# A change to a kernel

A Trainium2 kernel in raw Bass. Each change is traced through the code before it is run; then its result is given, and at the end why.

## The inputs

From the reference program:

~~~python
kernel_name = 'mk_conv_preact_d2_conv_nchw512_9ce20b'
~~~

The reference program's inputs, by name, type and shape:

~~~text
x: float32 [8, 512, 128, 128]
L0_conv_Wa: float32 [64, 64]
L0_conv_ba: float32 [64]
L0_conv_Wb: float32 [64, 64]
L0_conv_bb: float32 [64]
L0_conv_Wv: float32 [64, 64]
L0_conv_bv: float32 [64]
L1_conv_bias: float32 [512]
L1_conv_up_filter: float32 [12]
L1_conv_down_filter: float32 [12]
~~~

## The kernel

This version passes the check below. Parts that the changes do not touch are left out, as marked.

~~~python
import concourse.bass as bass
from concourse import mybir
from contextlib import ExitStack
B, C, H, W = 8, 512, 128, 128
P = 128
HEAD = 64
HPU = P // HEAD
UNITS = B * C // P
CPB = C // P
GROUP = C // 32
NG = P // GROUP
EPS = 1e-5
WB = 4
NBLK = W // WB
BS = WB * H
RING = 4
XCH = 16
IMG = 8
NBAT = P // IMG
YRING = 4
# ... lines 21 to 24 left out
UP = 2 * H + 10
# ... lines 26 to 30 left out
DR = 5
SLOPE, CLAMP = 0.2, 256.0
# ... lines 33 to 40 stand in the diff
    x_ch = x.rearrange("b (u c) h w -> (b u) c (h w)", c=P)
    x_row = x.rearrange("b (u c) h w -> (b u) h c w", c=P)
    out_row = out.rearrange("b (u c) h w -> (b u) h c w", c=P)
    ctx = ExitStack()
    with ctx:
        def sb(name, shape, dt=fp32):
            return ctx.enter_context(nc.sbuf_tensor(name, shape, dt))
        def pb(name, shape, dt=fp32):
            return ctx.enter_context(nc.psum_tensor(name, shape, dt))
        def sem(name):
            return ctx.enter_context(nc.semaphore(name))
        xc = sb("xc", [P, H * W])
        xh = sb("xh", [P, P, W])
        xc_wh = xc[:, :].rearrange("c (h w) -> c w h", w=W)
        xh_wc = xh[:, :, :].rearrange("h c w -> h w c")
# ... lines 56 to 62 stand in the diff
        ba_diag = sb("ba_diag", [P, P])
        bb_col = sb("bb_col", [P, 1])
        bv_col = sb("bv_col", [P, 1])
        bv_row = sb("bv_row", [1, P])
        bv_row4 = sb("bv_row4", [1, WB, P], bf16)
# ... lines 68 to 82 left out
        wbs = sb("wbs", [P, P])
        wvs = sb("wvs", [P, P])
        wvh = sb("wvh", [P, P], bf16)
# ... lines 86 to 94 stand in the diff
        bexp = sb("bexp", [P, RING])
        alpha = sb("alpha", [P, RING])
        sblk = sb("sblk", [P, RING])
        srun = sb("srun", [P, 1])
        rsum = sb("rsum", [P, 1])
        mrun = sb("mrun", [P, P])
# ... lines 101 to 105 left out
        xb_ = [sb(f"xb{i}", [P, WB, P], bf16) for i in range(2)]
        ev_ = pe_
        tmax = [sb(f"tmax{i}", [P, WB, HPU], bf16) for i in range(2)]
        tspr = [sb(f"tspr{i}", [P, WB, HPU, HEAD], bf16) for i in range(2)]
        rinv = [sb(f"rinv{i}", [P, WB, HPU]) for i in range(2)]
        yr_2 = [t[0:RR, :, :].rearrange("p a b -> p (a b)").bitcast(fp16).rearrange("p (t u) -> p t u", t=2) for t in xb_]
# ... lines 112 to 117 stand in the diff
        nmr1 = sb("nmr1", [P, 2])
        xn = sb("xn", [P, IMG, W])
# ... lines 120 to 122 left out
        yb = sb("yb", [P, YRING, 2, UP])
        yc = sb("yc", [P, 2, 2, REM, IMG])
        yr = sb("yr", [RR, 2, UP])
        yrb = sb("yrb", [RR, 2, REM, IMG])
# ... lines 127 to 132 stand in the diff
        xlate_wc = xlate.rearrange("p c w -> p w c")
        xhb = [xn[:, i * WB:(i + 1) * WB, :] for i in range(2)]
# ... lines 135 to 138 left out
        tiny = ps[:, 5, :]
# ... lines 140 to 146 left out
        n0_ps = ps[:, 6, 0:3]
        n1_ps = ps[:, 6, UP:UP + 2]
        o_ps = ps[:, 7, :]
        last_ps = [o_ps, dz_ps[1]]
        zr_ps = dz_ps[0]
# ... lines 152 to 157 left out
        s_xc = [sem(f"xc_pieces_loaded_{i}") for i in range(2)]
# ... lines 159 to 165 left out
        s_small = sem("vector_small_steps")
# ... lines 167 to 196 left out
        s_zz = sem("z_in_psum")
        s_zn = sem("z_sums_inverted")
# ... lines 199 to 204 stand in the diff
        s_sq1 = sem("norm1_sqrt_ready")
        s_sm1 = sem("norm1_small_steps")
# ... lines 207 to 226 left out
        s_r1 = sem("norm1_scales_ready")
# ... lines 228 to 231 left out
        ZCREDIT = 4
# ... lines 233 to 239 left out
        XCREDIT = 2
        SCREDIT = 2
        GROUPS = NG
# ... lines 243 to 246 left out
        def wait_alone(eng, semaphore, value):
            eng.wait_ge(semaphore, value)
            eng.sem_inc(s_alone, 1)
        def steps(eng, n, unroll, step, tail=1, head=0):
# ... lines 251 to 258 left out
        def _(sp):
            def load_xc(u, piece, par):
                n = H * W // XCH
                sp.dma_start(xc[:, bass.ts(piece, n)], x_ch[u, :, bass.ts(piece, n)]).then_inc(s_xc[par], 16)
            def load_xh(u, j, par):
                sp.dma_start(xh[:, bass.ts(j, IMG), :], x_row[u, :, bass.ts(j, IMG), :]).then_inc(s_xh[par], 16)
            last = (NBAT - 1) * IMG
# ... lines 266 to 283 left out
            for h in range(HPU):
# ... lines 285 to 288 left out
                sp.dma_start(bb_col[d, :], bb_.rearrange("(n a) -> n a", a=1)).then_inc(s_par, 16)
                sp.dma_start(bv_col[d, :], bv.rearrange("(n a) -> n a", a=1)).then_inc(s_par, 16)
# ... lines 291 to 293 left out
            sp.wait_ge(s_cst, 1)
            low, high = slice(0, HEAD), slice(HEAD, P)
            for k in (low, high):
                sp.dma_start(up_a[k, :, :], up_2[low, :, 0:UH]).then_inc(s_pack, 16)
                sp.dma_start(up_b[k, :, :], up_2[high, :, H:UP]).then_inc(s_pack, 16)
# ... lines 299 to 304 left out
            def unit(u, more):
                if more:
                    wait_alone(sp, s_xv, NBLK * (u + 1))
                    for i in range(2):
                        load_xc(u + 1, i, i)
                def swap_rows(n, par, half, step):
                    i = slice(half * HALF, (half + 1) * HALF)
                    hi, lo = t1[high, par, 0, i, 0:2 * P], t1[low, par, 1, i, 0:2 * P]
                    to, source = ((swap_t1[half], hi), (hi, lo), (lo, swap_t1[half]))[step]
                    if step:
                        wait_alone(sp, s_swt[half], SWAP * n + 16 * step)
                    sp.dma_start(to, source).then_inc(s_swt[half], 16)
                def batch(j, par, before, after):
                    g = NBAT * u + j
                    n = NSWT * u + j
                    if before(1):
# ... lines 321 to 328 stand in the diff
                        wait_alone(sp, s_st[par], 16 * (NBAT // 2 * u + j // 2))
                        if more:
                            load_xh(u + 1, j - 2, par)
                    if after(1):
                        wait_alone(sp, s_th, IMG * (g + 1) + HALF)
                        swap_rows(n, 1 - par, 0, 0)
                    if after(1):
                        wait_alone(sp, s_t1, IMG * (g + 1) + HALF)
                        swap_rows(n, 1 - par, 0, 1)
                        swap_rows(n, 1 - par, 0, 2)
                    if before(1):
                        wait_alone(sp, s_o, 2 * g + OCREDIT)
                        sp.dma_start(out_row[u, :, bass.ts(j - 1, IMG), :], xh[:, bass.ts(j - 1, IMG), :]).then_inc(s_st[1 - par], 16)
                    if after(1):
                        wait_alone(sp, s_th, IMG * (g + 2))
                        swap_rows(n, 1 - par, 1, 0)
                def store_last(half):
                    c, stored = last_half[half]
                    wait_alone(sp, s_o, 2 * NBAT * (u + 1) - 1 + half + OCREDIT)
                    sp.dma_start(out_row[u, :, c, :], xh[:, c, :]).then_inc(stored, 16)
                steps(sp, NBAT, 2, batch, 2)
                wait_alone(sp, s_st[0], 16 * (NBAT // 2 * (u + 1)))
# ... lines 351 to 354 left out
                wait_alone(sp, s_st[1], 16 * (NBAT // 2 * (u + 1)))
                if more:
                    load_last(u + 1, 0)
                wait_alone(sp, s_sl, 16 * (u + 1))
# ... lines 359 to 364 left out
        def _(pool):
# ... lines 366 to 410 left out
            def add_z(u, k, par):
                wait_alone(pool, s_zs, NBLK * u + k + 1 + ZCREDIT)
                xv = xh_wc[:, bass.ts(k, WB), :]
                nc.gpsimd.tensor_tensor(xv, xv, zs_[par][:].rearrange("p w h m -> p w (h m)"), ALU.add).then_inc(s_x1, 1)
            pool.sem_inc(s_x1, XCREDIT)
            pool.sem_inc(s_yq, YRING // 2)
            def clip_image(g, i, par):
# ... lines 418 to 420 left out
                if i % 2:
                    wait_alone(pool, s_yc, IMG * g + i + 1)
                    nc.gpsimd.tensor_copy(yc[:, par, :, :, i - 1:i + 1].rearrange("p c q i -> p i c q"),
                                          yb[:, (i - 1) % YRING:i % YRING + 1, :, 2 * P:UP]).then_inc(s_yq, 1)
            def remainder_high(g, par):
                v = yr[:, par, :]
                wait_alone(pool, s_yl, g + 1)
                nc.gpsimd.tensor_scalar(v, v, CLAMP, -CLAMP, ALU.min, ALU.max).then_inc(s_yrc, 1)
                wait_alone(pool, s_yrc, 4 * g + 1)
                nc.gpsimd.tensor_copy(yr_2[par][:, 0, :], v[:, 0:2 * P]).then_inc(s_yrc, 1)
            def remainder_low(g, par):
# ... lines 432 to 435 left out
                nc.gpsimd.tensor_tensor(yrb[:, par, :, :], v[:, 2 * P:UP].unsqueeze(2).to_broadcast([RR, REM, IMG]),
                                        own[:].unsqueeze(1).to_broadcast([RR, REM, IMG]), ALU.mult).then_inc(s_yrc, 1)
            def norm_low(par, q):
                c = slice(q * IMG // 4, (q + 1) * IMG // 4)
                return nc.gpsimd.tensor_tensor(xn_2[:, par, 1, c, :], xn[:, c, :], xn_2[:, par, 0, c, :], ALU.subtract)
            def norm_low_half(g, par, h):
                wait_alone(pool, s_xnh, 2 * g + h + 1)
                wait_alone(pool, s_xs, 2 * g + h + 1)
                norm_low(par, 2 * h)
                norm_low(par, 2 * h + 1).then_inc(s_xn, 1)
# ... lines 446 to 448 left out
            def first_batches(u):
                g = NBAT * u + 1
                wait_alone(pool, s_r1, GROUPS * u + 1)
                wait_alone(pool, s_xn, 2 * g)
                for h in range(2):
# ... lines 454 to 462 stand in the diff
                    if i == IMG - 1 and after(1):
                        keep_rows(g + 1, 1 - par)
                    clip_image(g, i, par)
                    if i == 1:
                        remainder_high(g, par)
# ... lines 468 to 470 left out
                    if after(2) and i >= now:
# ... lines 472 to 475 left out
                        last = norm_low(par, 2 * h + q)
                        if not before(1):
                            last = norm_low(par, 2 * h + 1)
                        if q or not before(1):
                            last.then_inc(s_xn, 1)
            with pool.Fori(0, UNITS) as u:
                for i in range(2):
                    wait_alone(pool, s_xh[i], 16 * (NBAT // 2 - 1) * (u + 1))
# ... lines 484 to 489 left out
                    spread(u, par, par)
                with pool.Fori(1, NBLK // 2) as k:
# ... lines 492 to 499 stand in the diff
        def _(act):
            act.sem_inc(s_y, YCREDIT)
            act.sem_inc(s_al, ACREDIT)
            def sqrt0(n):
                act.wait_ge(s_var0, n + 1)
                act.activation(t0, v0, ACT.Sqrt, bias=eps).then_inc(s_sq0, 1)
            def gather_c(k, r):
                act.activation(xcb[r].rearrange("p (w h) -> p w h", w=WB), xc_wh[:, bass.ts(k, WB), :],
                               ACT.Copy).then_inc(s_xcb, 1)
            def gather_first(u, k):
                for q in range(2):
                    act.wait_ge(s_xc[q], 16 * XCH // 2 * (u + 1))
                gather_c(k, k)
            def exp_block(u, k, r):
                now, last = slice(r, r + 1), slice((r - 1) % RING, (r - 1) % RING + 1)
                act.wait_ge(s_nm, NBLK * u + k + 1)
                act.activation(alpha[:, now], nrun[:, last], ACT.Exp, scale=-1.0,
                               bias=nrun[:, now]).then_inc(s_al, 1)
                act.activation(pe_[r % 2][:, :], b_ps[r], ACT.Exp, bias=bexp[:, now],
                               accum_out=sblk[:, now]).then_inc(s_p, 1)
# ... lines 520 to 522 left out
            def unit(u, more):
# ... lines 524 to 555 left out
                def norm(j, gr, h):
                    c = slice(h * HALF, (h + 1) * HALF)
                    act.wait_ge(s_xn, 2 * (NBAT * u + j - 1) + h + 1)
                    act.activation(xn[:, c, :], xh[:, bass.ds(j * IMG + h * HALF, HALF), :], ACT.Identity,
                                   scale=r1[:, gr:gr + 1], bias=nmr1[:, gr:gr + 1]).then_inc(s_xs, 1)
                def xn_high(j, par, gr, h):
                    c = slice(h * HALF, (h + 1) * HALF)
                    act.activation(xn_2[:, par, 0, c, :], xh[:, bass.ds(j * IMG + h * HALF, HALF), :], ACT.Identity,
                                   scale=r1[:, gr:gr + 1], bias=nmr1[:, gr:gr + 1]).then_inc(s_xnh, 1)
                def down_high(g, p):
                    act.wait_ge(s_dz, PAIRS * g + p + 1 + ONE)
                    act.activation(z1[:, p // 2, 0, p % 2 * 2:p % 2 * 2 + 2, :, :].rearrange("p r c h -> p (r c h)"),
                                   dz_ps[p % 2], ACT.Copy).then_inc(s_zh, 1)
                def remainder_high(g, bank):
                    act.wait_ge(s_zrp, g + 1 + ONE)
                    act.activation(zr[:, 0, :], bank[0:RR, 0:H], ACT.Copy).then_inc(s_zrh, 1)
                def batch(j, par, before, after):
                    g = NBAT * u + j
                    c0 = (u % CPB) * P + j * IMG
                    for i in range(IMG):
# ... lines 576 to 581 left out
                        act.activation(yb[:, i % YRING, :, :], y_ps[i % 2], ACT.Identity, scale=UPGAIN * GAIN,
                                       bias=bias_b[:, bass.ds(c0 + i, 1)]).then_inc(s_y, 1)
                        if after(1) and late:
                            t1_high(g + 1, i, 1 - par, 6)
                        if i == 0:
                            act.wait_ge(s_yrp, g + 1)
                            act.activation(yr[:, par, :], o_ps[0:RR, 0:UP], ACT.Identity, scale=UPGAIN * GAIN,
                                           bias=bias_r[:, bass.ds((u % CPB) * NBAT + j, 1)]).then_inc(s_yr, 1)
                        if i == 1 and before(1):
                            down_high(g - 1, 3)
                            remainder_high(g - 1, o_ps)
# ... lines 593 to 599 stand in the diff
                        now = 4 if first else LAG
                        if i == now and after(2) and par == 0:
                            act.wait_ge(s_r1, GROUPS * u + j // 2 + 2)
                        if now <= i < now + 4 and after(2):
                            if (i - now) % 2:
                                xn_high(j + 2, par, 1, (i - now) // 2)
                            else:
                                norm(j + 2, 1, (i - now) // 2)
# ... lines 608 to 615 stand in the diff
                xn_high(1, 1, 0, 0)
                for i in range(IMG):
                    t1_high(NBAT * u, i, 0, i)
# ... lines 619 to 628 stand in the diff
            for k in range(RING):
                gather_first(0, k)
            for k in range(RING):
# ... lines 632 to 636 left out
        def _(dve):
            def c_stats(k):
                return nc.vector.bn_stats(stc[:, bass.ds(k, 1), :].rearrange("p a b -> p (a b)"), xc[:, bass.ts(k, 512)])
            dve.sem_inc(s_z1, DCREDIT)
            dve.sem_inc(s_o, OCREDIT)
            dve.sem_inc(s_zs, ZCREDIT)
            dve.sem_inc(s_zr, ONE)
            dve.sem_inc(s_ma, SCREDIT)
            dve.sem_inc(s_sm1, SMALL1)
            n_par = 4 + 6 * HPU + REM
            dve.wait_ge(s_par, 16 * n_par)
# ... lines 648 to 654 stand in the diff
            nc.vector.memset(xbart[:], 0.0)
            nc.vector.tensor_scalar(bias_b[:], bias_b[:], GAIN, None, ALU.mult)
            nc.vector.tensor_scalar(bias_r[:], bias_r[:], GAIN, None, ALU.mult)
            for w in range(WB):
# ... lines 659 to 662 left out
            for k in range(TAPS):
                dve.wait_ge(s_cst_dve, k + 1)
                nc.vector.scalar_tensor_tensor(up_t[:], yflat[:, k * UP:(k + 1) * UP], f_up[:, k:k + 1], up_t[:],
                                               ALU.mult, ALU.add)
                nc.vector.scalar_tensor_tensor(dn_t[:], tflat[:, k * DB:(k + 1) * DB], f_dn[:, k:k + 1], dn_t[:],
                                               ALU.mult, ALU.add)
                o = TAPS * DB + k * IMG * DR
                nc.vector.scalar_tensor_tensor(dn_r[:].rearrange("p i q -> p (i q)"), tflat[0:RR, o:o + IMG * DR],
                                               f_dn[0:RR, k:k + 1], dn_r[:].rearrange("p i q -> p (i q)"),
                                               ALU.mult, ALU.add).then_inc(s_cst_dve, 1)
# ... lines 673 to 688 left out
            for i in range(2):
                dve.wait_ge(s_xc[i], 16 * XCH // 2)
            with dve.Fori(0, NBLK) as k:
                c_stats(k)
            def link(ins, done):
# ... lines 694 to 720 stand in the diff
                dve.wait_ge(s_m, bb + 1 + MCREDIT)
                dve.wait_ge(s_al, bb + 1 + ACREDIT)
                dve.wait_ge(s_ma, bb + SCREDIT)
                nc.vector.tensor_scalar(srun[:], srun[:], alpha[:, now], sblk[:, now], ALU.mult, ALU.add)
                nc.vector.scalar_tensor_tensor(mrun[:], mrun[:], alpha[:, now], m_ps[r % 2],
                                               ALU.mult, ALU.add).then_inc(s_ma, 1)
# ... lines 727 to 729 left out
            def max_block(u, k, r, before):
                bb = NBLK * u + k
                now, last = slice(r, r + 1), slice((r - 1) % RING, (r - 1) % RING + 1)
# ... lines 733 to 737 left out
                nc.vector.tensor_scalar(nrun[:, now], nblk[:, r % 2:r % 2 + 1], bbs[:, 0:1], nrun[:, last],
                                        ALU.subtract, ALU.min).then_inc(s_nblk, 1)
                dve.wait_ge(s_nblk, 2 * bb + 2)
                nc.vector.tensor_scalar(bexp[:, now], nrun[:, now], bbs[:, 0:1], None, ALU.add).then_inc(s_nm, 1)
                if before(1):
                    copy_t(bb - 1, (r - 1) % 2)
                if before(3):
# ... lines 745 to 753 stand in the diff
                base = N_NORM0 + N_SMALL * u
                def value_max(k, par):
# ... lines 756 to 761 left out
                steps(dve, NBLK, RING, max_b, head=RING)
# ... lines 763 to 769 left out
                nc.vector.tensor_scalar(xbar[:], mrun[:], rsum[:], None, ALU.mult).then_inc(s_xbar, 1)
                dve.wait_ge(s_xbp, u + 1)
                for h in range(HPU):
                    d = slice(h * HEAD, (h + 1) * HEAD)
                    last = nc.vector.tensor_scalar(xbart[d, d], tiny[d, d], r0[d, :], nmr0[d, :], ALU.mult, ALU.add)
                last.then_inc(s_xbt, 1)
                dve.wait_ge(s_gp, u + 1)
                nc.vector.tensor_tensor(gaug[:, :, 0:HEAD], tiny[:, P:2 * P].rearrange("p (h m) -> p h m", h=HPU),
                                        ba_diag[:].rearrange("p (h m) -> p h m", h=HPU), ALU.add).then_inc(s_g, 1)
                def norm_z(k, par):
                    bb = NBLK * u + k
                    dve.wait_ge(s_x1, bb + 1)
# ... lines 782 to 786 left out
                    nc.vector.tensor_tensor(zs_[par][:], zv, rinv[par][:].unsqueeze(3).to_broadcast([P, WB, HPU, HEAD]),
                                            ALU.mult).then_inc(s_zs, 1)
                def block_stats(k):
                    for gr, st in enumerate((stc, stg)):
                        last = nc.vector.bn_stats(st[:, bass.ds(k, 1), :].rearrange("p a b -> p (a b)"),
                                                  xh[:, gr * GROUP:(gr + 1) * GROUP, bass.ts(k, WB)])
                    return last
                def max_v(k, r, before, after):
                    par = r % 2
                    if before(1):
                        value_max(k, par)
                    if before(2):
# ... lines 799 to 840 stand in the diff
                        wait_alone(dve, s_sm1, e + 2)
                        nc.vector.tensor_scalar(v1[:, 1:2], nm1[:, 1, 0:1], nm1[:, 1, 0:1], nm1[:, 1, 1:2],
                                                       ALU.mult, ALU.add).then_inc(s_sm1, 1)
                    if step == 1:
                        wait_alone(dve, s_sm1, e + 3)
                        nc.vector.tensor_scalar(v1[:, 1:2], v1[:, 1:2], 0.0, -1.0, ALU.min, ALU.mult).then_inc(s_var1, 1)
                def next_scales(q):
                    e = SMALL1 * ((GROUPS - 1) * u + q)
                    dve.wait_ge(s_sq1, GROUPS * u + q + 1)
                    nc.vector.reciprocal(r1[:, 1:2], v1[:, 1:2]).then_inc(s_sm1, 1)
                    wait_alone(dve, s_sm1, e + 4)
                    nc.vector.tensor_tensor(nmr1[:, 1:2], nm1[:, 1, 0:1], r1[:, 1:2], ALU.mult).then_inc(s_sm1, 1)
                    wait_alone(dve, s_sm1, e + 5)
                    dve.sem_inc(s_r1, 1)
                def norm(h):
                    nc.vector.tensor_scalar(xn[:, h * HALF:(h + 1) * HALF, :], xh[:, h * HALF:(h + 1) * HALF, :], nm1[:, 0, 0:1],
                                            r1[:, 0:1], ALU.add, ALU.mult).then_inc(s_xs, 1)
                def norm_low(h):
                    dve.wait_ge(s_xnh, 2 * NBAT * u + h + 1)
                    dve.wait_ge(s_xs, 2 * NBAT * u + h + 1)
                    c = slice(h * HALF, (h + 1) * HALF)
                    nc.vector.tensor_tensor(xn_2[:, 0, 1, c, :], xn[:, c, :], xn_2[:, 0, 0, c, :],
                                            ALU.subtract).then_inc(s_xn, 1)
                def t1_low(g, i, par, bank, read=None):
                    dve.wait_ge(s_th, IMG * g + i + 1)
                    if read:
                        read()
                    nc.vector.tensor_tensor(t1[:, par, 1, i, :], ps[:, bank, 0:UP], t1[:, par, 0, i, :],
                                            ALU.subtract).then_inc(s_t1, 1)
# ... lines 870 to 875 left out
                    nc.vector.tensor_tensor(zr[:, 1, :], bank[0:RR, 0:H], zr[:, 0, :], ALU.subtract).then_inc(s_zr, 1)
                def add_out(g, j, half, bank):
# ... lines 878 to 886 stand in the diff
                    dve.wait_ge(s_yr, g + 1)
                    v = yr[:, par, :]
                    nc.vector.scalar_tensor_tensor(v, v, SLOPE, v, ALU.mult, ALU.max).then_inc(s_yl, 1)
                def batch(j, par, before, after):
                    g = NBAT * u + j
                    for i in range(IMG):
# ... lines 893 to 911 stand in the diff
                            down_low(g - 1, 3)
# ... lines 913 to 924 stand in the diff
                            group_stats(j // 2 + 2, i // 2 - 1 if first else (i + 1) // 3)
                        if group and i == 0:
# ... lines 927 to 943 stand in the diff
                    max_first(u + 1, 0)
                down_low(g, 3)
                remainder_low(g, zr_ps)
                if more:
                    max_first(u + 1, 1)
                for half in range(2):
                    add_out(g, NBAT - 1, half, last_ps[half])
                if more:
                    for k in range(2, RING):
# ... lines 953 to 957 left out
        def _(pe):
            def mm(o, l, r, start, stop=True, share=False):
                return nc.tensor.matmul(o, l, r, start=start, stop=stop, skip_group_check=share)
# ... lines 961 to 969 left out
            def keep_busy(n):
                for _ in range(n):
                    mm(ps[:, 7, 0:UP], up_2[:, 0, 0:P], up_2[:, 0, :], True)
            pe.sem_inc(s_zrp, ONE)
            pe.sem_inc(s_dz, ONE)
# ... lines 975 to 978 left out
            def norm0_bias(n):
                pe.wait_ge(s_nm0, n + 1)
                mm(n0_ps[:, 2:3], wb2[:], nm0, True).then_inc(s_bvp, 1)
# ... lines 982 to 984 left out
            def sum_block(bb, par):
# ... lines 986 to 988 left out
                for w in range(WB):
                    last = mm(m_ps[par], pt_[par][:, w * H:(w + 1) * H], xhb[par][:, w, :], w == 0, w == WB - 1)
                last.then_inc(s_m, 1)
            def attend_block(u, k, r, before, after):
# ... lines 993 to 998 left out
                for w in range(WB):
                    last = nc.tensor.transpose(pt_ps[par][:, w * H:(w + 1) * H], pe_[par][:, w * H:(w + 1) * H],
# ... lines 1001 to 1004 left out
            def unit(u, more):
                def v_t(k, par):
                    pe.wait_ge(s_xb, NBLK * u + k + 1)
                    mm(vt_ps[par], ones_row[:], bv_row4[:].rearrange("a w n -> a (w n)"), True)
                    for w in range(WB):
                        last = mm(vt_ps[par][:, w * P:(w + 1) * P], xb_[par][:, w, :], wvh[:], False, True,
# ... lines 1011 to 1015 left out
                def subtract_max(k, par):
                    pe.wait_ge(s_ts, NBLK * u + k + 1)
                    for w in range(WB):
                        last = mm(v_ps[par][:, w * H:(w + 1) * H],
                                  tspr[par][:, w, :, :].rearrange("p h m -> p (h m)"), nident[:], False,
                                  True, share=True)
                    last.then_inc(s_v, 1)
# ... lines 1023 to 1029 left out
                nc.tensor.transpose(tiny[:, 0:P], xbar[:], ident[:]).then_inc(s_xbp, 1)
                pe.wait_ge(s_xbt, u + 1)
                mm(tiny[:, P:2 * P], xbart[:], wa2[:], True).then_inc(s_gp, 1)
                def z(k, par):
                    pe.wait_ge(s_e, NBLK * u + k + 1)
                    pe.wait_ge(s_zs, NBLK * u + k - 2 + 1 + ZCREDIT)
                    for w in range(WB):
                        last = mm(z_ps[par][:, w, 0:HPU * (HEAD + 1)], ev_[par][:, w * H:(w + 1) * H],
                                  gaug[:].rearrange("p h m -> p (h m)"), True)
                    last.then_inc(s_zz, 1)
                def values(k, r, before, after):
# ... lines 1041 to 1046 left out
                        subtract_max(k, par)
                    if after(2):
# ... lines 1049 to 1057 stand in the diff
                        pe.wait_ge(s_xn, 2 * g + i // HALF + 1)
                    mm3(ps[:, i, 0:UP], xn_2[:, 0, 0, i, :], xn_2[:, 0, 1, i, :], up_2[:, 0, :], up_2[:, 1, :],
                        True).then_inc(s_s1, 1)
                def up_rows(g, i, par, first=None):
                    if i % HALF == 0:
                        pe.wait_ge(s_xn, 2 * g + i // HALF + 1)
                    if i:
                        pe.wait_ge(s_t1, IMG * g + i)
                    if first:
                        first()
                    mm3(s1_ps[:, 0:UP], xn_2[:, par, 0, i, :], xn_2[:, par, 1, i, :], up_2[:, 0, :], up_2[:, 1, :],
                        True).then_inc(s_s1, 1)
                def up_columns(g, i, par, swapped=None):
# ... lines 1071 to 1073 left out
                    for c in range(2):
                        v = slice(c * P, (c + 1) * P)
                        a, b = (t1[:, par, t, i, v] for t in range(2))
                        if swapped is None:
                            last = mm3(y_ps[i % 2][:, c, :], a, b, up_2[:, 0, :], up_2[:, 1, :], True)
                        else:
                            last = mm4(y_ps[i % 2][:, c, :], a, b, True)
                    last.then_inc(s_yp, 1)
# ... lines 1082 to 1084 left out
                def down_rows(g, i, par):
# ... lines 1086 to 1094 left out
                    if r:
                        pe.wait_ge(s_yrc, 4 * (g + 1))
                        for c in range(2):
# ... lines 1098 to 1100 left out
                            last = mm3(o, yr_2[par][:, 0, v], yr_2[par][:, 1, v], dr_2[:, 0, q, :], dr_2[:, 1, q, :], False)
                        last.then_inc(s_dz, 1)
# ... lines 1103 to 1116 left out
                def remainder_columns(g, par, bank):
                    pe.wait_ge(s_yq, PAIRS * (g + 1) + YRING // 2)
                    down(bank[0:RR, 0:H], yc[:, par, 0, :, :].rearrange("p q i -> p (q i)"),
# ... lines 1120 to 1128 stand in the diff
                        first = not before(1)
                        if first and i == 0:
                            pe.wait_ge(s_t1, IMG * g + 2)
                            up_columns(g, i, par)
                        if i == 0:
# ... lines 1134 to 1141 stand in the diff
                            down_rows(g, i - LAG, par)
                        elif before(1):
# ... lines 1144 to 1147 left out
                        if before(1):
# ... lines 1149 to 1151 left out
                            if i in (2, 4):
                                half = i // 4
                                pe.wait_ge(s_z1, 4 * (g - 1) + 2 * half + 2 + DCREDIT)
                                pe.wait_ge(s_zr, g + ONE)
                                pe.wait_ge(s_o, 2 * (g - 1) + half + OCREDIT)
# ... lines 1157 to 1165 stand in the diff
                steps(pe, NBAT, 2, batch, 2)
                g = NBAT * (u + 1) - 1
                if more:
# ... lines 1169 to 1175 left out
                if more:
# ... lines 1177 to 1224 left out
~~~

## The check

Each version is built for the chip and then run in the instruction-level simulator with its race detector on. The run must end, and the outputs must be finite and agree with the reference within bounds. A version can fail by a data race, a semaphore race, a deadlock, NaN or inf, wrong values, a read of memory that it has not written, or a refusal by the build. The simulator fills memory that was never written with NaN and refuses most reads of bytes that still belong to an earlier tile. The race detector takes semaphore waits and drains, with what follows from them, as order. Queue order serves between TensorE's matmuls and transposes, except in the row-tile case below; on another engine it does not order a compute instruction's write after an earlier compute instruction's read, whatever the distance. It also counts as data races, when nothing orders them, two engines on one PSUM bank and 32-partition quadrant, reads included; two matmuls from different row tiles of one tiling mode into one bank and quadrant; and two Pool instructions in which different Q7 cores both read or both write the same 16 partitions, the cores being counted from each operand's start partition. A wait on an engine's compute instruction covers its earlier compute instructions. Most reads of SBUF or PSUM bytes last written under another tensor's name are refused, padding included.

## Change 1, to the kernel above

~~~diff
--- before.py
+++ after.py
@@ -33,8 +33,9 @@
 GAIN = 2.0 ** 0.5
 UPGAIN = 4.0
 BIG = 3.0e38
-N_NORM0 = 8
-N_SMALL = N_NORM0 + 6
+N_NORM0 = 6
+N_SMALL = N_NORM0 + 8
+EARLY = 24
 def attention_then_filters(nc, x, WaT, ba, WbT, bb_, WvT, bv, bias, fup, fdn, out):
     fp32, bf16, fp16 = mybir.dt.float32, mybir.dt.bfloat16, mybir.dt.float16
     ALU, ACT, AX = mybir.AluOpType, mybir.ActivationFunctionType, mybir.AxisListType
@@ -56,7 +57,8 @@
         ident = sb("ident", [P, P])
         nident = sb("nident", [P, P], bf16)
         avg_c = sb("avg_c", [P, P])
-        avg_p = sb("avg_p", [P, P])
+        avg_a = sb("avg_a", [P, P])
+        avg_b = sb("avg_b", [P, P])
         wa2 = sb("wa2", [P, P])
         wb2 = sb("wb2", [P, P])
         wv2 = sb("wv2", [P, P])
@@ -86,9 +88,9 @@
         bvs = sb("bvs", [P, 1])
         bbs = sb("bbs", [P, 1])
         stc = sb("stc", [P, NBLK, 6])
-        stg = sb("stg", [P, NBLK, 6])
         mvc = sb("mvc", [P, 2])
         sc = sb("sc", [P, 12])
+        exp_at = sc[:, 7:8]
         nm0, ne0, r0, nmr0, v0, t0, eps = (sc[:, i:i + 1] for i in range(7))
         nblk = sb("nblk", [P, 2])
         nrun = sb("nrun", [P, RING])
@@ -112,6 +114,7 @@
         zs_ = [t[:, :].rearrange("p (w h m) -> p w h m", w=WB, h=HPU) for t in pt_]
         sth = sb("sth", [P, 4, 6])
         mvh = sb("mvh", [P, 2, 2])
+        mva = sb("mva", [P, 2, 2])
         nm1 = sb("nm1", [P, 2, 2])
         v1 = sb("v1", [P, 2])
         r1 = sb("r1", [P, 2])
@@ -127,6 +130,7 @@
         z1 = sb("z1", [P, 2, 2, HALF, 2, H], fp16)
         zr = sb("zr", [RR, 2, H], fp16)
         swap_t1 = [pe_[h][0:HEAD, :].bitcast(fp16).rearrange("p (i u) -> p i u", i=HALF) for h in range(2)]
+        stg = yb[:, 0, :, :].rearrange("p c u -> p (c u)")[:, 0:NBLK * 6].rearrange("p (k s) -> p k s", s=6)
         xcb_all = t1[:, 0, :, :, :].rearrange("p t i u -> p (t i u)").bitcast(fp32)
         xcb = [xcb_all[:, i * BS:(i + 1) * BS] for i in range(RING)]
         xlate = xn_2[:, :, :, :, :].rearrange("p a t i w -> p (a t i w)").bitcast(fp32).rearrange("p (c w) -> p c w", w=W)
@@ -199,6 +203,7 @@
         s_zs = sem("z_normalised")
         s_x1 = sem("x1_written")
         s_st1 = sem("norm1_group_stats")
+        s_gna = sem("norm1_early_stats_ready")
         s_gn1 = sem("norm1_stats_ready")
         s_gn1p = sem("norm1_averaged")
         s_var1 = sem("norm1_variance_ready")
@@ -321,8 +326,11 @@
                         wait_alone(sp, s_t1, IMG * (g + 1))
                         swap_rows(n - 1, par, 1, 1)
                         swap_rows(n - 1, par, 1, 2)
-                    if before(1) and after(1) and more:
+                    if before(1) and after(2) and more:
                         load_xc(u + 1, j + 1, 1 - par)
+                    if not after(3) and after(2) and more:
+                        wait_alone(sp, s_xc[par], 16 * (XCH // 2 * (u + 2) - 1))
+                        load_xc(u + 1, j + 2, par)
                     if not after(1) and more:
                         load_copy(u + 1)
                     if before(2):
@@ -454,9 +462,9 @@
                     c = slice(h * HALF, (h + 1) * HALF)
                     nc.gpsimd.tensor_scalar(xn[:, c, :], xh[:, IMG + h * HALF:IMG + (h + 1) * HALF, :], nm1[:, 0, 0:1],
                                             r1[:, 0:1], ALU.add, ALU.mult).then_inc(s_xs, 1)
-                for h in range(2):
-                    norm_low_half(g, 1, h)
+                norm_low_half(g, 1, 0)
                 keep_rows(NBAT * u, 0)
+                norm_low_half(g, 1, 1)
             def clip_batch(u, j, par, before, after):
                 g = NBAT * u + j
                 for i in range(IMG):
@@ -492,8 +500,7 @@
                     for par in range(2):
                         spread(u, 2 * k + par, par)
                         add_z(u, 2 * k + par - 2, par)
-                for par in range(2):
-                    add_z(u, NBLK - 2 + par, par)
+                add_z(u, NBLK - 2, 0)
                 first_batches(u)
                 steps(pool, NBAT, 2, lambda j, par, before, after: clip_batch(u, j, par, before, after), 2)
         @block.scalar
@@ -593,7 +600,7 @@
                         if i > 1 and i % 2:
                             down_high(g, i // 2 - 1)
                         first = not before(1)
-                        if first and i == 3:
+                        if first and i == 2:
                             sqrt1(slice(1, 2), 1)
                         if i == 0 and par == 0 and before(1) and after(2):
                             sqrt1(slice(1, 2), j // 2 + 1)
@@ -608,8 +615,10 @@
                         if not after(1) and more:
                             if i % 2:
                                 gather_first(u + 1, i // 2)
-                            if i == 4:
+                            if i == 3:
                                 sqrt0(u + 1)
+                            if i == IMG - 1:
+                                act.activation(exp_at, eps, ACT.Exp)
                 act.wait_ge(s_r1, GROUPS * u + 1)
                 for h in range(2):
                     xn_high(0, 0, 0, h)
@@ -619,10 +628,14 @@
                     if i == 2:
                         xn_high(1, 1, 0, 1)
                 steps(act, NBAT, 2, batch, 2)
-                down_high(NBAT * (u + 1) - 1, 3)
-                remainder_high(NBAT * (u + 1) - 1, zr_ps)
+                g = NBAT * (u + 1) - 1
                 if more:
-                    for k in range(RING):
+                    exp_block(u + 1, 0, 0)
+                down_high(g, 3)
+                remainder_high(g, zr_ps)
+                if more:
+                    gather_c(RING, 0)
+                    for k in range(1, RING):
                         exp_first(u + 1, k)
             act.wait_ge(s_cst, 1)
             sqrt0(0)
@@ -648,7 +661,8 @@
             dve.wait_ge(s_mask, 1)
             yflat = xh[:, 0:TAPS * UP // W + 1, :].rearrange("p a b -> p (a b)")
             tflat = yb[:, :, :, :].rearrange("p a b c -> p (a b c)")
-            nc.vector.memset(avg_p[:], 1.0 / P)
+            nc.vector.memset(avg_a[:], EARLY / NBLK / P)
+            nc.vector.memset(avg_b[:], (NBLK - EARLY) / NBLK / P)
             nc.vector.memset(ones_row[:], 1.0)
             nc.vector.memset(eps, EPS)
             nc.vector.memset(gaug[:], 0.0)
@@ -694,27 +708,29 @@
                 ins.then_inc(s_small, 1)
                 wait_alone(dve, s_small, done)
             def norm0_stats(n, done):
-                link(nc.vector.memset(srun[:], 0.0), done + 1)
-                link(nc.vector.bn_aggr(mvc[:], stc[:].rearrange("p a b -> p (a b)")), done + 2)
+                nc.vector.memset(srun[:], 0.0)
+                nc.vector.memset(nrun[:, RING - 1:RING], BIG)
+                nc.vector.memset(mrun[:], 0.0)
+                link(nc.vector.bn_aggr(mvc[:], stc[:].rearrange("p a b -> p (a b)")), done + 1)
                 nc.vector.scalar_tensor_tensor(mvc[:, 1:2], mvc[:, 0:1], mvc[:, 0:1], mvc[:, 1:2], ALU.mult,
                                                ALU.add).then_inc(s_gn0, 1)
             def norm0_variance(n, done):
                 dve.wait_ge(s_gn0p, n + 1)
                 nc.vector.tensor_scalar(sc[:, 0:2], n0_ps[:, 0:2], -1.0, None, ALU.mult).then_inc(s_nm0, 1)
                 wait_alone(dve, s_nm0, n + 1)
-                link(nc.vector.scalar_tensor_tensor(t0, nm0, nm0, ne0, ALU.mult, ALU.add), done + 3)
+                link(nc.vector.scalar_tensor_tensor(t0, nm0, nm0, ne0, ALU.mult, ALU.add), done + 2)
                 nc.vector.tensor_scalar(v0, t0, 0.0, -1.0, ALU.min, ALU.mult).then_inc(s_var0, 1)
-            def norm0_scales(n, done):
+            def norm0_weights(n, done):
                 dve.wait_ge(s_sq0, n + 1)
-                link(nc.vector.reciprocal(r0, t0), done + 4)
-                link(nc.vector.tensor_scalar(wbs[:], wb2[:], r0, None, ALU.mult), done + 5)
-                link(nc.vector.tensor_scalar(wvs[:], wv2[:], r0, None, ALU.mult), done + 6)
+                link(nc.vector.reciprocal(r0, t0), done + 3)
+                nc.vector.tensor_scalar(wbs[:], wb2[:], r0, None, ALU.mult)
+                link(nc.vector.tensor_scalar(wvs[:], wv2[:], r0, None, ALU.mult), done + 4)
+            def norm0_bias(n, done):
                 nc.vector.tensor_copy(wvh[:], wvs[:])
                 nc.vector.tensor_tensor(nmr0, nm0, r0, ALU.mult)
                 dve.wait_ge(s_bvp, n + 1)
-                link(nc.vector.scalar_tensor_tensor(bbs[:], n0_ps[:, 2:3], r0, bb_col[:], ALU.mult, ALU.add), done + 7)
-                nc.vector.memset(nrun[:, RING - 1:RING], BIG)
-                link(nc.vector.memset(mrun[:], 0.0), done + 8)
+                link(nc.vector.scalar_tensor_tensor(bbs[:], n0_ps[:, 2:3], r0, bb_col[:], ALU.mult, ALU.add), done + 5)
+                dve.sem_inc(s_small, 1)
                 dve.sem_inc(s_w, 1)
             def add_block(bb, r):
                 now = slice(r % RING, r % RING + 1)
@@ -745,9 +761,8 @@
                     add_block(bb - 3, r - 3)
             def max_first(u, k):
                 max_block(u, k, k, lambda b: k >= b)
-            norm0_stats(0, 0)
-            norm0_variance(0, 0)
-            norm0_scales(0, 0)
+            for step in (norm0_stats, norm0_variance, norm0_weights, norm0_bias):
+                step(0, 0)
             for k in range(RING):
                 max_first(0, k)
             def unit(u, more):
@@ -799,42 +814,54 @@
                         norm_z(k - 2, par)
                     if before(4):
                         block_stats(k - 4)
+                    if not after(RING):
+                        early_stats(k + RING - NBLK)
+                def early_stats(step):
+                    for gr, st in enumerate((stc, stg)):
+                        if step == gr:
+                            link(nc.vector.bn_aggr(mva[:, gr, :], st[:, 0:EARLY, :].rearrange("p a b -> p (a b)")), base + 2 + gr)
+                    if step == 2:
+                        for gr in range(2):
+                            last = nc.vector.scalar_tensor_tensor(mva[:, gr, 1:2], mva[:, gr, 0:1], mva[:, gr, 0:1],
+                                                                  mva[:, gr, 1:2], ALU.mult, ALU.add)
+                        last.then_inc(s_gna, 1)
                 steps(dve, NBLK, RING, max_v)
                 for k in range(2):
                     norm_z(NBLK - 2 + k, k)
+                    if k == 1:
+                        wait_alone(dve, s_zs, NBLK * (u + 1) + ZCREDIT)
+                        xv = xh_wc[:, bass.ts(NBLK - 1, WB), :]
+                        nc.vector.tensor_tensor(xv, xv, zs_[1][:].rearrange("p w h m -> p w (h m)"), ALU.add).then_inc(s_x1, 1)
                     block_stats(NBLK - 4 + k)
+                wait_alone(dve, s_x1, NBLK * (u + 1) + XCREDIT)
                 for k in range(2):
-                    wait_alone(dve, s_x1, NBLK * u + NBLK - 1 + k + XCREDIT)
                     last = block_stats(NBLK - 2 + k)
                 last.then_inc(s_st1, 1)
                 def group_stats(gr, q):
                     return nc.vector.bn_stats(sth[:, q, :], xh[:, bass.ds(gr * GROUP + q * 4, 4), :].rearrange("p c w -> p (c w)"))
                 wait_alone(dve, s_st1, (GROUPS - 1) * u + 1)
-                link(nc.vector.bn_aggr(mvh[:, 0, :], stc[:].rearrange("p a b -> p (a b)")), base + 2)
+                link(nc.vector.bn_aggr(mvh[:, 0, :], stc[:, EARLY:NBLK, :].rearrange("p a b -> p (a b)")), base + 4)
                 nc.vector.scalar_tensor_tensor(mvh[:, 0, 1:2], mvh[:, 0, 0:1], mvh[:, 0, 0:1], mvh[:, 0, 1:2],
                                                ALU.mult, ALU.add).then_inc(s_gn1, 1)
                 dve.wait_ge(s_gn1p, GROUPS * u + 1)
-                link(nc.vector.tensor_scalar(nm1[:, 0, :], tiny[:, 0:2], -1.0, None, ALU.mult), base + 3)
+                link(nc.vector.tensor_scalar(nm1[:, 0, :], tiny[:, 0:2], -1.0, None, ALU.mult), base + 5)
                 link(nc.vector.scalar_tensor_tensor(v1[:, 0:1], nm1[:, 0, 0:1], nm1[:, 0, 0:1], nm1[:, 0, 1:2],
-                                                    ALU.mult, ALU.add), base + 4)
+                                                    ALU.mult, ALU.add), base + 6)
                 nc.vector.tensor_scalar(v1[:, 0:1], v1[:, 0:1], 0.0, -1.0, ALU.min, ALU.mult).then_inc(s_var1, 1)
-                dve.wait_ge(s_sq1, GROUPS * u + 1)
-                link(nc.vector.reciprocal(r1[:, 0:1], v1[:, 0:1]), base + 5)
-                link(nc.vector.tensor_tensor(nmr1[:, 0:1], nm1[:, 0, 0:1], r1[:, 0:1], ALU.mult), base + 6)
-                dve.sem_inc(s_r1, 1)
                 def next_stats(q, step, first):
                     e = SMALL1 * ((GROUPS - 1) * u + q)
                     if step == 0:
                         wait_alone(dve, s_st1, (GROUPS - 1) * u + q)
-                        partial = stg[:] if first else sth[:]
+                        partial = stg[:, EARLY:NBLK, :] if first else sth[:]
                         nc.vector.bn_aggr(mvh[:, 1, :], partial.rearrange("p a b -> p (a b)")).then_inc(s_sm1, 1)
                     if step == 1:
                         wait_alone(dve, s_sm1, e + 1)
                         nc.vector.tensor_scalar(mvh[:, 1, 1:2], mvh[:, 1, 0:1], mvh[:, 1, 0:1], mvh[:, 1, 1:2],
                                                        ALU.mult, ALU.add).then_inc(s_gn1, 1)
-                def next_means(q):
+                def next_means(q, first):
                     dve.wait_ge(s_gn1p, GROUPS * u + q + 1)
-                    nc.vector.tensor_scalar(nm1[:, 1, :], n1_ps, -1.0, None, ALU.mult).then_inc(s_sm1, 1)
+                    nc.vector.tensor_scalar(nm1[:, 1, :], n1_ps, -1.0 if first else -NBLK / (NBLK - EARLY), None,
+                                            ALU.mult).then_inc(s_sm1, 1)
                 def next_variance(q, step):
                     e = SMALL1 * ((GROUPS - 1) * u + q)
                     if step == 0:
@@ -878,9 +905,16 @@
                     dve.wait_ge(s_op, 2 * g + half + 1)
                     v = xh[:, bass.ds(j * IMG + half * HALF, HALF), :].rearrange("p c w -> p (c w)")
                     nc.vector.tensor_tensor(v, bank, v, ALU.add).then_inc(s_o, 1)
-                for h in range(2):
-                    norm(h)
-                    norm_low(h)
+                next_stats(1, 0, True)
+                dve.wait_ge(s_sq1, GROUPS * u + 1)
+                link(nc.vector.reciprocal(r1[:, 0:1], v1[:, 0:1]), base + 7)
+                link(nc.vector.tensor_tensor(nmr1[:, 0:1], nm1[:, 0, 0:1], r1[:, 0:1], ALU.mult), base + 8)
+                dve.sem_inc(s_r1, 1)
+                norm(0)
+                next_stats(1, 1, True)
+                norm_low(0)
+                norm(1)
+                norm_low(1)
                 for i in range(IMG):
                     t1_low(NBAT * u, i, 0, i)
                 def remainder_leaky(g, par):
@@ -893,19 +927,19 @@
                         first = not before(1)
                         group = par and after(3)
                         q = 1 if first else j // 2 + 2
-                        read_means = first and i == 2 or group and i == 5
-                        if first and i == 4:
+                        read_means = group and i == 5
+                        if first and i == 3:
                             next_scales(q)
                         if i == 1 and par == 0 and before(1) and after(2):
                             next_scales(j // 2 + 1)
                         late = first and i == 0
                         if after(1) and not late:
-                            t1_low(g + 1, i, 1 - par, 6, (lambda: next_means(q)) if read_means else None)
+                            t1_low(g + 1, i, 1 - par, 6, (lambda: next_means(q, False)) if read_means else None)
                         v = yb[:, i % YRING, :, :]
                         dve.wait_ge(s_y, IMG * g + i + 1 + YCREDIT)
                         nc.vector.scalar_tensor_tensor(v, v, SLOPE, v, ALU.mult, ALU.max).then_inc(s_lr, 1)
                         if after(1) and late:
-                            t1_low(g + 1, i, 1 - par, 6)
+                            t1_low(g + 1, i, 1 - par, 6, lambda: next_means(q, True))
                         if i == 1:
                             remainder_leaky(g, par)
                         if i == 1 and before(1):
@@ -913,12 +947,10 @@
                             remainder_low(g - 1, o_ps)
                         if i > 1 and i % 2:
                             down_low(g, i // 2 - 1)
-                        if first and i in (1, 2) or group and i in (2, 3):
-                            for step in (range(2) if first else (i - 2,)):
-                                if first and i == 2:
-                                    next_variance(q, step)
-                                else:
-                                    next_stats(q, step, first)
+                        if group and i in (2, 3):
+                            next_stats(q, i - 2, False)
+                        if first and i < 2:
+                            next_variance(q, i)
                         if group and i in (6, 7):
                             next_variance(q, i - 6)
                         if par == 0 and after(4) and i in ((2, 4, 6) if first else (0, 4, 6)):
@@ -927,17 +959,22 @@
                             group_stats(q, 3).then_inc(s_st1, 1)
                         if before(1) and i in (3, 5):
                             add_out(g - 1, j - 1, i // 4, o_ps)
-                        if more and i in ((4, 7) if after(1) else (0, 1)):
+                        if more and after(2) and i in (4, 7):
                             dve.wait_ge(s_xc[par], 16 * (XCH // 2 * (u + 1) + j // 2 + 1))
-                            c_stats(2 * j + (i + 1) // 2 % 2 if not after(1) else 2 * j + i // 7)
+                            c_stats(2 * j + i // 7)
+                        if more and after(1) and not after(2) and i % 2 == 0:
+                            dve.wait_ge(s_xc[i // 4], 16 * XCH // 2 * (u + 2))
+                            c_stats(2 * j + i // 2)
                         if more and not after(1):
                             tail = base + N_SMALL - N_NORM0
+                            if i == 0:
+                                norm0_stats(u + 1, tail)
                             if i == 2:
-                                norm0_stats(u + 1, tail)
+                                norm0_variance(u + 1, tail)
                             if i == 4:
-                                norm0_variance(u + 1, tail)
-                            if i == 6:
-                                norm0_scales(u + 1, tail)
+                                norm0_weights(u + 1, tail)
+                            if i == 5:
+                                norm0_bias(u + 1, tail)
                 steps(dve, NBAT, 2, batch, 2)
                 g = NBAT * (u + 1) - 1
                 if more:
@@ -1049,9 +1086,14 @@
                         v_t(k + 2, par)
                 steps(pe, NBLK, RING, values)
                 z(NBLK - 1, 1)
-                keep_busy(42)
+                def means(o, slot, early):
+                    if early:
+                        mm(o, avg_a[:], mva[:, slot, :], True, False)
+                    mm(o, avg_b[:], mvh[:, slot, :], not early, True).then_inc(s_gn1p, 1)
+                keep_busy(24)
+                pe.wait_ge(s_gna, u + 1)
                 pe.wait_ge(s_gn1, GROUPS * u + 1)
-                mm(tiny[:, 0:2], avg_p[:], mvh[:, 0, :], True).then_inc(s_gn1p, 1)
+                means(tiny[:, 0:2], 0, True)
                 keep_busy(26)
                 def first_rows(g, i):
                     if i % HALF == 0:
@@ -1120,9 +1162,9 @@
                          yc[:, par, 1, :, :].rearrange("p q i -> p (q i)"), True)
                     mm(bank[0:RR, H - DR:H], yrb[:, par, :, :].rearrange("p q i -> p (q i)"), dn_rs[:], False, True,
                        share=True).then_inc(s_zrp, 1)
-                def group_average(q):
+                def group_average(q, first):
                     pe.wait_ge(s_gn1, GROUPS * u + q + 1)
-                    mm(n1_ps, avg_p[:], mvh[:, 1, :], True).then_inc(s_gn1p, 1)
+                    means(n1_ps, 1, first)
                 def batch(j, par, before, after):
                     g = NBAT * u + j
                     for i in range(IMG):
@@ -1134,8 +1176,8 @@
                             pe.wait_ge(s_t1, IMG * (g + 1))
                         if after(1):
                             q = 1 if first else j // 2 + 2
-                            average = first and i == 2 or par and after(3) and i == 5
-                            up_rows(g + 1, i, 1 - par, (lambda: group_average(q)) if average else None)
+                            average = first and i == 0 or par and after(3) and i == 5
+                            up_rows(g + 1, i, 1 - par, (lambda: group_average(q, first)) if average else None)
                         if not first or i:
                             up_columns(g, i, par, NSWT * u + j if before(1) else None)
                         if i >= LAG:
@@ -1157,9 +1199,9 @@
                                 down_columns(half, o_ps)
                                 down_remainder(half, o_ps)
                         if not after(1) and more:
-                            if i == 3:
+                            if i == 2:
                                 norm0_average(u + 1)
-                            if i == 5:
+                            if i == 4:
                                 norm0_bias(u + 1)
                 for i in range(IMG):
                     first_rows(NBAT * u, i)
~~~

### Trace

1. Hunks in order.
   - Constants: N_NORM0 8→6, N_SMALL = N_NORM0+8 (14 as before), EARLY 24.
   - `avg_p` splits into `avg_a` and `avg_b`. `stg` becomes a view of `yb[:, 0]`. `exp_at` is `sc` column 7. `mva` and `s_gna` are new.
   - SP: `xc` piece 15 goes out in batch 13.
   - Pool: `keep_rows` sits between the two norm halves, and the last `add_z` is removed.
   - ACT: `sqrt1` at i=2, `sqrt0` at i=3, a dummy Exp, and `exp_block(u+1,0,0)` ahead of `down_high(g,3)`.
   - DVE: norm0 is re-split, early statistics are added, DVE adds block 31, group-1 statistics move earlier, and `c_stats` 30 and 31 move to j=14.
   - PE: two-part averages in banks 5 and 6; `norm0_average` and `norm0_bias` at i=2 and i=4.

2. Space and new names. `stg` frees 768 bytes per partition; `avg_b` adds 512 and `mva` 16, so the total shrinks. The `stg` view takes 192 of the 2*UP = 532 floats of slot 0. `avg_a` and `avg_b` are memset in setup, and `mva` by `bn_aggr`. Hidden uses of `avg_p` or `sc` column 7 cannot be seen.

3. `s_small` counts. norm0: stats +1, variance +2, weights +3 and +4, bias +5, then `dve.sem_inc(s_small, 1)` gives +6 = N_NORM0. Unit: base+1 is hidden, early +2 and +3, late +4, +5, +6, reciprocal +7, nmr1 +8, so tail = base+8. The sum is 14, with each wait following its own increment.

4. SP pieces. j=1..13 loads pieces 2..14. At j=13, `not after(3) and after(2)` holds (16 and 15 against 16), and piece 15 goes out on `s_xc[1]` after a wait for 16*(8(u+2)-1). Odd pieces 1..13 are seven, so that value is exact. Can DVE's j=13 wait for piece 13 be met by piece 15's increments? It asks for the same 16*(8(u+1)+7), and piece 15 starts only once that is reached; no mixing. DVE at j=14 waits 128*(u+2) on each parity and takes statistics 28, 29 (piece 14) and 30, 31 (piece 15). All 32 are covered.

5. Does `bn_aggr` in `norm0_stats` (j=15, i=0) see `c_stats(31)`, issued at j=14, i=6? DVE first waits `s_y` for image 0 of batch 15. That needs PE `up_columns`, which follows `pe.wait_ge(s_t1, IMG * (g + 1))`, met only by the t1_low issued at j=14, i=7. This wait chain covers the statistics. The three memsets before `bn_aggr` are covered by its link.

6. norm0 handshakes at j=15. DVE i=0 raises `s_gn0`; PE averages at the end of i=2; DVE i=2 waits for `s_gn0p` after `s_y` of image 2, which comes from an earlier PE instruction. ACT i=3 takes the sqrt after DVE i=2; DVE i=4 takes the reciprocal; PE i=4 makes the bias product; DVE i=5 reads it. PE's i=4 `s_o` wait needs `add_out` at DVE i=3, already earlier. No cycle. Bank 6: the last t1_low read is covered by PE's full `s_t1` wait, and PE's write of column 2 waits for `s_nm0`, raised by DVE's read.

7. Is `stg` in `yb` slot 0 safe? The first `block_stats(0)` comes at k=4, after `norm_z(2)` waited `s_x1` >= 32u+3. The earlier total is 32u+2, so Pool's `add_z(0)` is complete, and with it the clips and `yc` copies of the previous unit. Slot 0's next write is ACT's image 0, which needs `up_columns`, hence `s_t1` >= IMG*g+2. Those t1_low instructions follow `next_stats(1, 0, True)`, the last `stg` reader, whose completion is waited at `s_sm1` e+1. Ordered on both sides.

8. `s_x1` now has two producers. `norm_z(31)` waits 32u+32, which is 30 Pool adds. DVE then waits for its own `s_zs` (32(u+1)+ZCREDIT), adds block 31 and increments. Pool's block 30 may increment before or after. Does any wait stop between? `block_stats(29)` needs only the 30 adds already seen; the next wait is `NBLK * (u + 1) + XCREDIT`, the full total. The next unit starts from a settled count. The two blocks are disjoint columns of `xh`. Step 8 is not a semaphore race.

9. Early statistics. `not after(RING)` gives k=28..31, steps 0..3. At k=28 records 0..24 exist and 0..23 are read. Record 23 was written at k=27, and the reciprocal-to-multiply dependency in `norm_z(26)` should carry a wait past it, but lines 782 to 786 are left out. `stg` is read at k=29, after a link that covers record 23. `mva` is squared at k=30 after both links, and the increment on the second instruction covers both.

10. Weights: `avg_a` = 24/32/128 and `avg_b` = 8/32/128, so the two-matmul sum is the mean over 32 records. Later groups use only `avg_b`, and `-NBLK / (NBLK - EARLY)` = -4 restores 1/128. Flags: start with stop False, then start False with stop True; for later groups `not early` gives start True. Nothing intervenes between the pair on PE. The Trainium skill's PSUM page says that a later start clears bits, not data, so `n1_ps` survives the following `s1_ps` matmul.

11. Group 1 in batch 0. PE at i=0 runs `group_average` inside `up_rows`, which skips its `s_t1` wait for i=0. Are bank 6's readers finished? The i==0 branch has already waited `s_t1` >= IMG*(g+1), which covers t1_low(6) and, through `s_th`, ACT. DVE reads `n1_ps` after `s_th` and before the t1_low that releases `up_rows` i=1. Then variance at i=0 and 1 (e+2, e+3), ACT sqrt at i=2, scales at i=3, and ACT's `s_r1` wait at i=4: forward all the way.

12. Pool order. `s_xn` and `s_xs` keep their order. `keep_rows(NBAT*u, 0)` concerns batch 0, whose t1 needs DVE, PE and ACT but not the second half of batch 1. Its body is left out; no cycle appears in printed lines.

13. ACT tail. `exp_block(u+1,0,0)` waits for `s_nm`, raised by `max_first(u+1,0)`, which DVE issues before `down_low(g,3)`. Block 0's maximum therefore could not depend on bank releases by `down_low`, and ACT coming later with `down_high` adds no visible cycle. `gather_c(RING, 0)` overwrites `xcb[0]` after `s_nm` proves that the block-0 matmul has finished. The rest of PE's tail is left out.

14. No fault is found. The riskiest new access is `stg` in `yb` slot 0, closed by `dve.wait_ge(s_x1, bb + 1)` on one side and PE's `s_t1` wait on the other. What remains uncertain is the hidden wait in `norm_z` and the hidden PE tail. The forecast is that the version will pass.

Verdict before the run: it passes the check (chance of passing: 82 in 100).

### Result

The version failed with a data race.

~~~text
RaceCondition: Single-core race (core 0)
READ(stc) without proper synchronization with prior op WRITE(stc) which is DVE instruction #62, but this READ is only synchronized with DVE instructions through #58.
Prior Instruction I-4639 : DVE BNStats out=[dt.float32@stc_set:R[DVE_tmp_4650][[192, 128], [1, 6]]] in=[dt.float32@xc_set:R[DVE_tmp_4644][[16384, 128], [1, 512]]] 
Current Instruction I-4657 : DVE BNStatsAggregate out=[dt.float32@mvc_set:[[2, 128], [1, 2]]] in=[dt.float32@stc_set:[[192, 128], [1, 192]]]  update:S[vector_small_steps]++1
~~~

## Trying a fix

The unsynchronised write is `BNStats`, DVE #62, with register offsets into `stc` and `xc`; the read is `BNStatsAggregate` into `mvc`, and DVE's own progress is proven only through #58. This fits setup: `dve.Fori(0, NBLK)` runs `c_stats(k)`, then `norm0_stats(0, 0)` issues three bare memsets and aggregates. Before the change, `link(nc.vector.memset(srun[:], 0.0), done + 1)` stood between them, and its wait covered the loop. Removing that link set off the fault. Step 5 followed only the call in batch 15, where `s_y` gives order. The repair needs a wait that covers the statistics, or an explicit drain, after them and before the aggregate. Linking the `mrun` memset covers both calls. The padding increment in `norm0_bias` supplies its count, so `N_NORM0` stays 6. No other printed place shows this slip.

~~~diff
--- before.py
+++ after.py
@@ -711,6 +711,6 @@
                 nc.vector.memset(srun[:], 0.0)
                 nc.vector.memset(nrun[:, RING - 1:RING], BIG)
-                nc.vector.memset(mrun[:], 0.0)
-                link(nc.vector.bn_aggr(mvc[:], stc[:].rearrange("p a b -> p (a b)")), done + 1)
+                link(nc.vector.memset(mrun[:], 0.0), done + 1)
+                link(nc.vector.bn_aggr(mvc[:], stc[:].rearrange("p a b -> p (a b)")), done + 2)
                 nc.vector.scalar_tensor_tensor(mvc[:, 1:2], mvc[:, 0:1], mvc[:, 0:1], mvc[:, 1:2], ALU.mult,
                                                ALU.add).then_inc(s_gn0, 1)
@@ -719,17 +719,16 @@
                 nc.vector.tensor_scalar(sc[:, 0:2], n0_ps[:, 0:2], -1.0, None, ALU.mult).then_inc(s_nm0, 1)
                 wait_alone(dve, s_nm0, n + 1)
-                link(nc.vector.scalar_tensor_tensor(t0, nm0, nm0, ne0, ALU.mult, ALU.add), done + 2)
+                link(nc.vector.scalar_tensor_tensor(t0, nm0, nm0, ne0, ALU.mult, ALU.add), done + 3)
                 nc.vector.tensor_scalar(v0, t0, 0.0, -1.0, ALU.min, ALU.mult).then_inc(s_var0, 1)
             def norm0_weights(n, done):
                 dve.wait_ge(s_sq0, n + 1)
-                link(nc.vector.reciprocal(r0, t0), done + 3)
+                link(nc.vector.reciprocal(r0, t0), done + 4)
                 nc.vector.tensor_scalar(wbs[:], wb2[:], r0, None, ALU.mult)
-                link(nc.vector.tensor_scalar(wvs[:], wv2[:], r0, None, ALU.mult), done + 4)
+                link(nc.vector.tensor_scalar(wvs[:], wv2[:], r0, None, ALU.mult), done + 5)
             def norm0_bias(n, done):
                 nc.vector.tensor_copy(wvh[:], wvs[:])
                 nc.vector.tensor_tensor(nmr0, nm0, r0, ALU.mult)
                 dve.wait_ge(s_bvp, n + 1)
-                link(nc.vector.scalar_tensor_tensor(bbs[:], n0_ps[:, 2:3], r0, bb_col[:], ALU.mult, ALU.add), done + 5)
-                dve.sem_inc(s_small, 1)
+                link(nc.vector.scalar_tensor_tensor(bbs[:], n0_ps[:, 2:3], r0, bb_col[:], ALU.mult, ALU.add), done + 6)
                 dve.sem_inc(s_w, 1)
             def add_block(bb, r):
~~~

The memset's completion covers every earlier DVE instruction, so its wait puts all of the loop's `stc` records before the aggregate. The six links give counts 1 to 6, one each, so `base` and `tail` still agree and no storage is added. The main risk is a second fault that setup hid, likely in the early statistics with the left-out lines of `norm_z`, or in the reordered ACT tail. A pass remains more likely than not. Chance of passing: 80 in 100.

The patched version passed the check.

The run confirms that a wait before the aggregate clears the race; the patched version was not run on a chip. The patch cures the fault in setup. In batch 15, where the chain of step 5 already gives order, the same wait adds order that is not needed, and that call gives up issuing the memsets and `bn_aggr` without a wait between them. A wait placed after the setup loop alone would have spared it; that form was not run, and it would rest on the chain of step 5, part of which stands in left-out lines.

## Why change 1 failed

The check's own text decides the case: semaphore waits and drains count as order, and on an engine other than TensorE queue order does not stand in for them here.

Chip harm is unclear and was not run. The Trainium skill's page on VectorE perf modes says the DRAIN does not make a same-engine read-after-write safe, but that one intervening DVE op removed the staleness in its measured cases. Three memsets intervene here, though `bn_stats` into `bn_aggr` was not among those cases.

The trace in hindsight. Step 5 asked whether "`bn_aggr` in `norm0_stats` (j=15, i=0)" sees `c_stats(31)`, and its chain through `s_y` and `s_t1` holds for that call. The prologue call, `step(0, 0)`, was never visited. Step 5's remark that the memsets "are covered by its link" says nothing about the input of `bn_aggr`, because `link` waits after the instruction it is given.

Step 3 recounted the `s_small` values correctly, the bare `dve.sem_inc(s_small, 1)` included, but it did not ask what the removed link on the `srun` memset had protected. Step 14's "No fault is found" falls with the omission in step 5. Its list of what remains uncertain names hidden lines only, while the fault stood in the printed setup code. The patched version keeps the total of 6 that step 3 counted, now made of six links.

To carry over. When a change takes a semaphore wait off a harmless-looking instruction, list what that wait ordered besides the instruction's own output. Check the later reads and writes that rested on it at every call site, the prologue call as well as the one in the loop.
